# A change to a kernel

A Trainium2 kernel in raw Bass. Each change is traced through the code before it is run; then its result is given, and at the end why.

## The inputs

From the reference program:

~~~python
kernel_name = 'mk_xattn_ffn_d2_seqx_r4_1ce000'
~~~

The reference program's inputs, by name, type and shape:

~~~text
x: float32 [16, 128, 256]
ctx_1024: float32 [16, 128, 256]
L0_xattn_igate_kernel: float32 [768, 4]
L0_xattn_igate_bias: float32 [4]
L0_xattn_fgate_kernel: float32 [768, 4]
L0_xattn_fgate_bias: float32 [4]
L0_xattn_outnorm_scale: float32 [256]
L0_ffn_w_gate: float32 [768, 256]
L0_ffn_w_up: float32 [768, 256]
L0_ffn_w_down: float32 [256, 768]
L1_xattn_w_q: float32 [256, 256]
L1_xattn_b_q: float32 [256]
L1_xattn_w_k: float32 [256, 256]
L1_xattn_b_k: float32 [256]
L1_xattn_w_v: float32 [256, 256]
L1_xattn_b_v: float32 [256]
L1_xattn_w_o: float32 [256, 256]
L1_xattn_b_o: float32 [256]
L1_ffn_w_router: float32 [256, 8]
L1_ffn_wi: float32 [8, 256, 1024]
L1_ffn_wo: float32 [8, 1024, 256]
~~~

## The kernel

This version passes the check below. Parts that the changes do not touch are left out, as marked.

~~~python
from contextlib import ExitStack
import numpy as np
import concourse.bass as bass
from concourse import mybir
F32 = mybir.dt.float32
BF16 = mybir.dt.bfloat16
I32 = mybir.dt.int32
U32 = mybir.dt.uint32
I16 = mybir.dt.int16
U16 = mybir.dt.uint16
ALU = mybir.AluOpType
ACT = mybir.ActivationFunctionType
AX = mybir.AxisListType
P = 128
ROUND = 12582912.0
# ... lines 16 to 19 left out
def steps(eng, n, stages):
    deepest = max(lag for _, lag in stages)
    total = n + deepest
    first = deepest + 2
    turns = max(0, (n - first) // 2)
# ... lines 25 to 31 left out
    last = first + 2 * turns if turns else first
    for s in range(first):
        one(s)
    if turns:
        with eng.Fori(0, turns) as i:
            for d in range(2):
                for fn, lag in stages:
                    b = first + d - lag
# ... lines 40 to 48 left out
def at(t, b):
    if isinstance(b, int):
# ... lines 51 to 55 left out
def free_after(eng, sem, b, per=1):
    if isinstance(b, int) and b < 2:
        return
    eng.wait_ge(sem, (b - 1) * per)
def build(nc, A, out):
    x_d = A["x"].rearrange("b s d -> s b d")
    ctx_d = A["ctx_1024"].rearrange("b s d -> s b d")
    NB, S, D = A["x"].shape
# ... lines 64 to 66 left out
    FF = A["L0_ffn_w_gate"].shape[0]
    FT = FF // P
# ... lines 69 to 81 left out
    with ctx:
# ... lines 83 to 88 left out
        out_rows = out.rearrange("b s d -> (b s) d")
        ident = sb("ident", [P, P])
        ones = sb("ones", [P, P])
        tri = sb("tri", [P, P])
        stri = sb("stri", [P, P], BF16)
        onesb = sb("onesb", [P, P], BF16)
        cidx = sb("cidx", [P, NG, SELW], BF16)
        ids = sb("ids", [P, 2 * NB + WIDE], BF16)
        pidx = sb("pidx", [P, 2], I32)
        par = sb("par", [P, 2])
        pick = sb("pick", [P, 2], BF16)
        gb = sb("gb", [P, 2 * NH0])
        oscale = sb("oscale", [P, D])
        bv = sb("bv", [P, D])
        bo = sb("bo", [P, D])
        bq = sb("bq", [P, KD])
        bk = sb("bk", [P, KD])
        wrt_f = sb("wrt", [P, KD * NE + P])
        wrt = wrt_f[:, 0:KD * NE].rearrange("p (k e) -> p k e", k=KD)
        F3 = sb("F3", [P, 3072])
        T = F3[:, 0:512].rearrange("p (u d) -> p u d", u=2)
        XCT = F3[:, 512:1536].rearrange("p (u k n) -> p u k n", u=2, k=4)
        Cu = F3[:, 1536:2048].rearrange("p (u d) -> p u d", u=2)
        XC4 = [F3[:, o:o + 1024].rearrange("p (k n) -> p k n", k=KD) for o in (512, 2048)]
        wT = [sb("wTq", [P, KD, D])[:, :, :], F3[:, 2048:2560].rearrange("p (k d) -> p k d", k=KD),
              F3[:, 2560:3072].rearrange("p (k d) -> p k d", k=KD), sb("wTo", [P, KD, D])[:, :, :]]
        wupT = sb("wupT", [P, KD, FF])
        wgtT = sb("wgtT", [P, KD, FF])
        wdnT = sb("wdnT", [P, FT, D])
        X = sb("X", [P, NB, D])
        XIT = sb("XIT", [P, KD * NB * S])
        KT = sb("KT", [P, KD, NB * S])
        VW = NH1 * (DH1 + 1)
        Vf = sb("V", [P, NB * VW + WIDE])
        V = Vf[:, 0:NB * VW].rearrange("p (b h d) -> p b h d", b=NB, h=NH1)
        arena = sb("arena", [P, 2 * FT * NB * S])
        def view(o, *shape):
            n = int(np.prod(shape))
            names = "abcd"[:len(shape)]
            ap = arena[:, o:o + n]
            if len(shape) == 1:
                return ap
            kw = {names[k]: shape[k] for k in range(1, len(shape))}
            return ap.rearrange(f"p ({' '.join(names)}) -> p {' '.join(names)}", **kw)
        HALF = FT * NB * S
        U = view(0, FT, NB * S)
        G = view(HALF, FT, NB * S)
        HU = view(0, NB, NH0, DH0 + 1)
        HN = HU[:, :, :, 0:DH0]
        VUW = NH0 * (DH0 + 1)
        VUf = view(4160, NB * VUW + DH0)
        VU = VUf[:, 0:NB * VUW].rearrange("p (b h d) -> p b h d", b=NB, h=NH0)
        HD = view(8384, 2, NH0, P)
        HC = view(9408, 2, NH0, P)
        XL = view(0, NB, D)
        CX = view(HALF, NB, D)
        WN = view(HALF + 4096, 3, 1536)
        LN = view(HALF + 4096 + 4608, 4, KD, D)
        def tiles(buf, o, dt=F32):
            n = 2 * FT * P // (1 if dt == F32 else 2)
# ... lines 149 to 156 stand in the diff
        XITv = XIT[:, :].rearrange("p (k n) -> p k n", k=KD)
        PR = view(0, 2, NH1, P)
        PT = view(4096, 2, NH1, P)
        KM = view(8192, 2, KD, 2, P)
        AO = view(9728, 2, D)
        AT = view(10240, 2, KD, P)
        OS = view(10752, 2, 4, P)
        HT = view(0, 2, NFT, ROWS)
        XE = view(5120, 2, 3, RW)
        XET = view(6704, 2, KD, ROWS)
        YG = view(7984, 3, D)
        SEL = view(8752, 2 * NB * SELW // 2).bitcast(BF16).rearrange("p (u b c) -> p u b c", u=2, b=NB)
        XR = view(12160, NB, RW)
        YH = view(12160 - D, D)[0:SHORT]
        WI = view(16384, 2, KD, NF)
        WO = view(20480, 2, NFT, D)
        wgate = view(11568, 6, BLK)
        late_b = view(11824, P // 2).bitcast(BF16)
        ident_b = view(11888, P // 2).bitcast(BF16)
        ST = sb("ST", [P, NB * NH0, 6])
        mean = sb("mean", [P, NB * NH0])
        rstd = sb("rstd", [P, NB * NH0])
        s1 = sb("s1", [P, NB * NH0])
        s2 = sb("s2", [P, NB * NH0])
        s3 = sb("s3", [P, NB * NH0])
        var = sb("var", [P, NB * NH0])
        lnv = sb("lnv", [P, NB * NH0])
        yv = sb("yv", [P, NB * NH0])
        GA = view(HALF + 4096 + 4608 + 2048, NB, 2 * NH0)
        AG = sb("AG", [P, NB, 2 * NH0])
        lf = view(11248, NB, NH0)
        az = view(11312, NB, NH0)
        ez = view(11376, NB, NH0)
        Acol = view(11440, NB, NH0)
        aT = view(10864, P)[0:NB * NH0]
        mT = view(10992, P)[0:NB * NH0]
        zT = view(11120, P)[0:NB * NH0]
        nm = sb("nm", [P, NB, NH0])
        nmx = view(11504, NB, NH0)
        den = sb("den", [P, 2, NB * NH0])
        am = sb("am", [P, 2, 24])
        gm = sb("gm", [P, 2])
        gr = sb("gr", [2, 2])
        gd = sb("gd", [2, 2])
        sc = sb("sc", [P, 24])
        wam, wsc, winv = (view(10432 + 144 * n, 3, 48) for n in range(3))
        rm = sb("rm", [P, 2, NH1])
        rs = sb("rs", [P, 2, NH1])
        LG = XR[:, :, D:]
        r1 = sb("r1", [P, NB])
        gcol = sb("gcol", [P, 2, 3])
        token = sb("token", [P, NE, 3], U32)
        OHs = XIT[:, 0:128].bitcast(BF16)
        cum = XIT[:, 128:256].bitcast(BF16)
        tmp = XIT[:, 256:512].rearrange("p (g e k t) -> p g e k t", g=NG, e=NE, k=TOPK)
        OH = OHs.rearrange("p (g e k t) -> p k g t e", g=NG, e=NE, k=TOPK)
        q1 = XIT[:, 1280:1408].rearrange("p (b e) -> p b e", b=NB)
        rank8 = XIT[:, 1408:1536].rearrange("p (b e) -> p b e", b=NB)
        place = XIT[:, 1536:1664].rearrange("p (g e t) -> p g e t", g=NG, e=NE)
        segm = XIT[:, 1792:2048]
# ... lines 217 to 252 left out
        def F_b(t, b):
            return t[:, :, cols(b, P)]
        @block.sync
        def _(sp):
# ... lines 257 to 273 left out
            sp.dma_start(WN[:, 0, :].rearrange("p (t d) -> p t d", t=FT), A["L0_ffn_w_up"].rearrange("(t p) d -> p t d", p=P)).then_inc(s["wbig_in"], 16)
            sp.dma_start(WN[:, 1, :].rearrange("p (t d) -> p t d", t=FT), A["L0_ffn_w_gate"].rearrange("(t p) d -> p t d", p=P)).then_inc(s["wbig_in"], 16)
# ... lines 276 to 288 left out
            def weights_in(e, u, h):
                if isinstance(e, int) and e < 2:
                    sp.wait_ge(s["gm_ready"], 4)
                free_after(sp, s["h_done"], e, NFT)
                sp.dma_start(WI[:, u], A["L1_ffn_wi"][bass.ds(e, 1)].squeeze(0).rearrange("(k p) f -> p k f", p=P)).then_inc(s[f"wi_in{u}"], 16)
            def weights_out(e, u, h):
                free_after(sp, s["ec_done"], e, 3)
# ... lines 296 to 300 left out
            for q in range(XQ):
                sp.wait_ge(s["x3_ready"], 4 * q + 4)
                sp.dma_start(out.rearrange("b s d -> s b d")[:, 4 * q:4 * q + 4, :], X[:, 4 * q:4 * q + 4, :]).then_inc(s["x3_out"], 16)
            xr = xr_d.rearrange("(b p) d -> p b d", p=P)
            for q in range(XQ):
                sp.wait_ge(s["xr_ready"], 2 * q + 2)
                sp.dma_start(xr[:, 4 * q:4 * q + 4, 0:D], XR[:, 4 * q:4 * q + 4, 0:D]).then_inc(s["xr_out"], 16)
            sp.wait_ge(s["probs"], 1)
            sp.dma_start(xr[:, :, D:], LG[:, :, :]).then_inc(s["xr_out"], 16)
            def both(e, u, h):
                if isinstance(e, int) and e < 2:
                    return
                weights_in(e, u, h)
                weights_out(e, u, h)
            steps(sp, NE, [(both, 0)])
            sp.wait_ge(s["rows_out"], 16 * 3 * NE)
            sp.wait_ge(s["x3_out"], 16 * XQ)
        @block.gpsimd
        def _(pool):
            link = chain(pool, "pool_chain")
            nc.gpsimd.memset(ones[:, :], 1.0)
            nc.gpsimd.memset(onesb[:, :], 1.0)
            nc.gpsimd.memset(ids[:, :], 0.0)
            nc.gpsimd.memset(zT[:, :], 0.0)
            nc.gpsimd.memset(V[:, :, :, DH1:], 1.0)
            nc.gpsimd.memset(Vf[:, NB * VW:], 0.0)
            nc.gpsimd.memset(wgate[:, :, 2 * NH0:], 0.0)
            link(nc.gpsimd.memset(late_b[:, :], 0.0))
            link(nc.gpsimd.memset(stri[:, :], 0.0))
            nc.gpsimd.memset(wrt_f[:, KD * NE:], 0.0)
            nc.gpsimd.memset(VU[:, :, :, DH0:], 1.0)
            nc.gpsimd.memset(VUf[:, NB * VUW:], 0.0)
            link(nc.gpsimd.memset(ident[:, :], 0.0))
            nc.gpsimd.affine_select(out=ident[:, :], in_=ident[:, :], compare_op=ALU.not_equal, fill=1.0,
                                    base=0, pattern=[[-1, P]], channel_multiplier=1)
            nc.gpsimd.affine_select(out=tri[:, :], in_=ones[:, :], compare_op=ALU.is_ge, fill=0.0,
                                    base=0, pattern=[[1, P]], channel_multiplier=-1)
            nc.gpsimd.affine_select(out=stri[:, :], in_=stri[:, :], compare_op=ALU.is_gt, fill=-1.0,
                                    base=0, pattern=[[1, P]], channel_multiplier=-1)
            nc.gpsimd.affine_select(out=late_b[:, :], in_=late_b[:, :], compare_op=ALU.is_ge, fill=1e30,
                                    base=0, pattern=[[1, P]], channel_multiplier=-1)
            nc.gpsimd.iota(pidx[:, 0:1], pattern=[[0, 1]], base=0, channel_multiplier=1).then_inc(s["consts"], 1)
            def copy_v(b):
                c = CX[:, b, :].rearrange("p (h d) -> p h d", h=NH0)
                nc.gpsimd.tensor_tensor(VU[:, b, :, 0:DH0], c, ones[:, 0:DH0].unsqueeze(1).broadcast_to([P, NH0, DH0]), ALU.mult).then_inc(s["v_copied"], 1)
            pool.wait_ge(s["xln_ready"], NB // 4)
            for q in range(XQ):
                pool.wait_ge(s[f"c_in{q}"], 16)
                for b in range(4 * q, 4 * q + 4):
                    copy_v(b)
            def w_times(b, u, h):
                if b == 0:
                    pool.wait_ge(s["w_inv"], 1)
                nc.gpsimd.tensor_tensor(W_b(b), W_b(b), S_b(winv, b).unsqueeze(2).broadcast_to([P, WB, BLK]), ALU.mult).then_inc(s["w_in_steps"], 1)
            def w_scale(b, u, h):
                pool.wait_ge(s["w_rounded"], b + 1)
                nc.gpsimd.tensor_tensor(W_b(b), W_b(b), S_b(wsc, b).unsqueeze(2).broadcast_to([P, WB, BLK]), ALU.mult).then_inc(s["w_q"], 1)
            flat(NB, [(w_times, 0), (w_scale, 1)])
            pool.wait_ge(s["late_in"], 16 * 6)
            def h_scale(b, u, h):
                pool.wait_ge(s["h_normed"], b + 1)
# ... lines 362 to 367 stand in the diff
                    pool.wait_ge(s["k_kept"], 8)
                free_after(pool, s["scores"], b)
                for r in range(2):
                    last = nc.gpsimd.tensor_tensor(KM[:, u, :, r, :], KT[:, :, cols(b, P)], par[:, r:r + 1].unsqueeze(2).broadcast_to([P, KD, P]), ALU.mult)
                last.then_inc(s["km_ready"], 1)
            def add_bo(b, u, h):
                pool.wait_ge(s["xn3"], b + 1)
                nc.gpsimd.tensor_tensor(at(X, b), at(X, b), bo[:, :], ALU.add).then_inc(s["bo_added"], 1)
            steps(pool, NB, [(split_keys, 0), (add_bo, 0)])
            pool.wait_ge(s["scores"], NB)
            nc.gpsimd.iota(rank8[:, :, :], pattern=[[0, NB], [-1, NE]], base=NE, channel_multiplier=0,
                           allow_small_or_imprecise_dtypes=True)
            nc.gpsimd.iota(cidx_f[:, 0, 0:CAP], pattern=[[1, CAP]], base=1, channel_multiplier=0, allow_small_or_imprecise_dtypes=True)
            nc.gpsimd.memset(cidx_f[:, 0, CAP:], -1.0)
            nc.gpsimd.iota(cidx_f[:, 1, 0:P], pattern=[[1, P]], base=1, channel_multiplier=0, allow_small_or_imprecise_dtypes=True)
            nc.gpsimd.memset(cidx_f[:, 1, P:CAP], -1.0)
            nc.gpsimd.iota(cidx_f[:, 1, CAP:], pattern=[[1, SPARE]], base=P + 1, channel_multiplier=0, allow_small_or_imprecise_dtypes=True)
            nc.gpsimd.iota(ids_f[:, :, 0], pattern=[[P, NB]], base=-NB * P, channel_multiplier=0, allow_small_or_imprecise_dtypes=True)
            nc.gpsimd.iota(ids_f[:, :, 1], pattern=[[0, NB]], base=0, channel_multiplier=1, allow_small_or_imprecise_dtypes=True)
            link(nc.gpsimd.iota(segm[:, :], pattern=[[0, NG * NE], [1, TOPK * TG]], base=0,
                                channel_multiplier=0, allow_small_or_imprecise_dtypes=True))
            nc.gpsimd.tensor_scalar(segm[:, :], segm[:, :], 1.0, None, ALU.min).then_inc(s["tables"], 1)
            pool.wait_ge(s["xr_ready"], NB // 2)
            nc.gpsimd.memset(XE[:, :, :, :], 0.0)
            link(nc.gpsimd.memset(YG[:, :, :], 0.0))
            def indirect(e, c, dram, sbuf, gather):
                n = P if c < 2 else ROWS - 2 * P
                where = bass.IndirectOffsetOnAxis(ap=token[0:n, e, c:c + 1], axis=0)
                if gather:
                    return nc.gpsimd.indirect_dma_start(out=sbuf[0:n, c, :], out_offset=None, in_=dram, in_offset=where,
                                                        bounds_check=NB * S - 1, oob_is_err=False)
                return nc.gpsimd.indirect_dma_start(out=dram, out_offset=where, in_=sbuf[0:n, c, :], in_offset=None,
                                                    bounds_check=NB * S - 1, oob_is_err=False)
            pool.wait_ge(s["xr_out"], 16 * (XQ + 1))
            pool.wait_ge(s["x3_out"], 16 * XQ)
            def rows_in(e):
                pool.wait_ge(s["token_ready"], e + 1)
                if e >= 2:
                    pool.wait_ge(s["xe_tr"], e - 1)
                    pool.wait_ge(s["gcol_ready"], e - 1)
                for c in range(3):
                    indirect(e, c, xr_d, XE[:, e % 2], True).then_inc(s[f"xe_in{e % 2}"], 16)
            rows_in(0)
            for e in range(NE):
                if e + 1 < NE:
                    rows_in(e + 1)
                if e >= 1:
                    pool.wait_ge(s["rows_out"], 16 * 3 * e)
                for c in range(3):
                    indirect(e, c, out_rows, YG, True).then_inc(s["yg_in"], 16)
                for n, c in enumerate((2, 0, 1)):
                    pool.wait_ge(s["y_ready"], 3 * e + n + 1)
                    indirect(e, c, out_rows, YG, False).then_inc(s["rows_out"], 16)
        @block.scalar
        def _(act):
            link = chain(act, "act_chain")
            def rsqrt(k, n, lo=0):
                act.wait_ge(s["ln_var"], k + 1)
                link(nc.scalar.activation(lnv[:, lo:lo + n], var[:, lo:lo + n], ACT.Ln))
                nc.scalar.activation(yv[:, lo:lo + n], lnv[:, lo:lo + n], ACT.Exp, scale=-0.5).then_inc(s["ln_y"], 1)
            nc.scalar.preload_act_table_set("natural_log_exp_and_others")
            rsqrt(0, NB)
            def xt_keep(p):
                act.wait_ge(s["tx_done"], p + 1)
                nc.scalar.activation(XITv[:, :, 2 * p * P:(2 * p + 2) * P], ps[p % 2][:, :].rearrange("p (k n) -> p k n", k=KD), ACT.Copy, scale=0.125).then_inc(s["xt_ready"], 1)
            def ct_keep(p):
                act.wait_ge(s["tc_done"], p + 1)
                nc.scalar.activation(KT[:, :, 2 * p * P:(2 * p + 2) * P], ps[2 + p % 2][:, :].rearrange("p (k n) -> p k n", k=KD), ACT.Copy).then_inc(s["ct_ready"], 1)
# ... lines 436 to 442 left out
            link(nc.scalar.activation(ez[:, :, :], az[:, :, :], ACT.Exp, scale=-1.0))
            nc.scalar.activation(ez[:, :, :], ez[:, :, :], ACT.Ln, bias=1.0).then_inc(s["fgate_act"], 1)
            act.wait_ge(s["fgate_dve"], 5)
            nc.scalar.activation(nm[:, :, :], nmx[:, :, :], ACT.Exp, scale=-1.0).then_inc(s["fgate_act"], 1)
            def decay(b, u, h):
                act.wait_ge(s["mb_done"], b + 1)
                free_after(act, s["c_ready"], b)
                for n in range(NH0):
                    last = nc.scalar.activation(HD[:, u, 2 * (n % 2) + n // 2, :], ps[2 + u][:, n * P:(n + 1) * P], ACT.Exp,
                                                bias=AG[:, b, NH0 + n:NH0 + n + 1], scale=-1.0)
                last.then_inc(s["decay"], 1)
            def copy_u(b, u, h):
                act.wait_ge(s["av_done"], b + 1)
                nc.scalar.activation(at(HU, b), pC[:, u, 0:NH0 * (DH0 + 1)].rearrange("p (h d) -> p h d", h=NH0), ACT.Copy).then_inc(s["u_copied"], 1)
            for t in range(NB // 2 + 1):
                for b in (2 * t, 2 * t + 1):
                    if b < NB:
                        decay(b, b % 2, 0)
                for b in (2 * t - 2, 2 * t - 1):
                    if b >= 0:
                        copy_u(b, b % 2, 0)
            for i in range(2):
                n = W_ORDER[i]
                act.wait_ge(s["wtr_done"], i + 1)
                nc.scalar.activation(wT[n - 9], ps[2 + i % 2][:, :].rearrange("p (k c) -> p k c", k=2), ACT.Copy).then_inc(s["wtr_copied"], 1)
            rsqrt(1, NB * NH0)
            act.wait_ge(s["head_stat"], 1)
            def head_norm(b, u, h):
                for n in range(NH0 - 1):
                    last = nc.scalar.activation(at(HU, b)[:, n, 0:DH0], at(HU, b)[:, n, 0:DH0], ACT.Identity, scale=rstd[:, cols(b * NH0 + n, 1)], bias=s2[:, cols(b * NH0 + n, 1)])
                last.then_inc(s["h_normed"], 1)
            def keys(c):
                act.wait_ge(s["v_done"], 2 * c + 2)
                for e in range(KD):
                    nc.scalar.activation(KT[:, e, 512 * c:512 * c + 512], (pA, pB)[c % 2][:, e, :], ACT.Identity, bias=bk[:, e:e + 1]).then_inc(s["k_kept"], 1)
            def weights_copy(i):
                n = W_ORDER[i]
                if n < 9:
                    dst = (wupT, wgtT)[n // 3][:, :, :].rearrange("p k (g c) -> p k g c", g=3)[:, :, n % 3, :] if n < 6 else \
                        wdnT[:, 2 * (n - 6):2 * (n - 6) + 2, :]
                else:
                    dst = wT[n - 9]
                act.wait_ge(s["wtr_done"], i + 1)
                nc.scalar.activation(dst, ps[2 + i % 2][:, :].rearrange("p (k c) -> p k c", k=2), ACT.Copy).then_inc(s["wtr_copied"], 1)
            act.wait_ge(s["late_in"], 16 * 6)
            for b in range(NB):
                head_norm(b, b % 2, b // 2)
                if b == 3:
                    keys(0)
                if b == 9:
                    keys(1)
            keys(2)
            rsqrt(2, NB)
            keys(3)
            def copy_x(b):
                act.wait_ge(s["tr3_done"], b + 1)
                nc.scalar.activation(XITv[:, :, b * P:(b + 1) * P], ps[b % 2][:, 0:2 * P].rearrange("p (k n) -> p k n", k=2), ACT.Copy).then_inc(s["xit_ready"], 1)
            for b in range(NB):
                copy_x(b)
                if b % 3 != 2:
                    weights_copy(2 + b - b // 3)
            def evacuate(dst, name, c, f):
                act.wait_ge(s[f"{name}_done"], c * FT + f + 1)
                nc.scalar.activation(dst[:, f, cols(c, 512)], ps[2 + f][:, :], ACT.Copy).then_inc(s[f"{name}_out"], 1)
            def gate_chunk(c):
                for f in range(FT):
                    evacuate(G, "gate", c, f)
            gate_chunk(0)
            with act.Fori(1, 3) as c:
                gate_chunk(c)
            gate_chunk(3)
# ... lines 514 to 539 stand in the diff
                up_chunk(c)
            up_chunk(3)
            nc.scalar.preload_act_table_set("natural_log_exp_and_others")
            act.wait_ge(s["sc_up"], 1)
            def up_int(b, u, h):
                free_after(act, s["prod"], b)
                nc.scalar.activation(UI[:, u], F_b(U, b), ACT.Copy, scale=sc[:, 6:7]).then_inc(s["u_int"], 1)
            def g2_int(b, u, h):
                free_after(act, s["prod"], b)
                nc.scalar.activation(G2[:, u], F_b(G, b), ACT.Copy, scale=sc[:, 10:11]).then_inc(s["g2_int"], 1)
            steps(act, NB, [(up_int, 0), (g2_int, 0)])
            def xt_copy(p):
                act.wait_ge(s["c_tr"], p + 1)
                c = p // 2
                if c >= 2:
                    act.wait_ge(s["c_q"], 2 * c - 2)
                nc.scalar.activation(XC4[c % 2][:, :, (p % 2) * 2 * P:(p % 2 + 1) * 2 * P], ps[TURN_BANK[p]][:, :].rearrange("p (k n) -> p k n", k=KD), ACT.Copy).then_inc(s["c_xt"], 1)
            def q_out(c, e):
                act.wait_ge(s["c_q"], 2 * c + e + 1)
                nc.scalar.activation(XITv[:, e, 512 * c:512 * c + 512], ps[QUERY_BANK[c][e]][:, :], ACT.Identity, scale=0.25, bias=bq[:, e:e + 1]).then_inc(s["qt_ready"], 1)
            rsqrt(3, 8)
            xt_copy(0)
            xt_copy(1)
            rsqrt(4, 4, 8)
            xt_copy(2)
            q_out(0, 0)
            q_out(0, 1)
            xt_copy(3)
            def exps(b, u, e):
                act.wait_ge(s["s_sub"], 2 * b + e + 1)
                part = PR[:, u, e * NH1 // 2:(e + 1) * NH1 // 2, :]
                nc.scalar.activation(part, part, ACT.Exp).then_inc(s["p_ready"], 1)
            def os_copy(b, u):
                act.wait_ge(s["pv_done"], b + 1)
                free_after(act, s["o_tr"], b)
                nc.scalar.activation(OS[:, u], ps[5][:, :].rearrange("p (t n) -> p t n", t=4), ACT.Copy).then_inc(s["os_ready"], 1)
            def pt_copy(b, u, g):
                if g == 0:
                    free_after(act, s["pv_done"], b)
                act.wait_ge(s["pt_tr"], b * 4 + g + 1)
                nc.scalar.activation(PT[:, u, 4 * g:4 * g + 4, :], pC[:, BANK_OF[g], :].rearrange("p (k n) -> p k n", k=4), ACT.Copy).then_inc(s["pt_ready"], 1)
            def at_copy(b, u):
                act.wait_ge(s["a_tr"], b + 1)
                free_after(act, s["o_done"], b)
                nc.scalar.activation(AT[:, u], ps[4][:, 0:2 * P].rearrange("p (k n) -> p k n", k=2), ACT.Copy).then_inc(s["at_ready"], 1)
            def xt4(p):
                act.wait_ge(s["d_tr"], p + 1)
                nc.scalar.activation(KT[:, :, 2 * p * P:(2 * p + 2) * P], ps[p % 2][:, :].rearrange("p (k n) -> p k n", k=KD), ACT.Copy).then_inc(s["d_xt"], 1)
            def lt_copy():
                act.wait_ge(s["d_lg"], 1)
                nc.scalar.activation(XCT[:, 0].rearrange("p k n -> p (k n)"), ps[2][:, :], ACT.Copy).then_inc(s["d_lt"], 1)
            xt_copy(4)
            xt_copy(5)
            q_out(1, 0)
            q_out(1, 1)
            rsqrt(5, 4, 12)
            for t in range(NB + 4):
                x, y, o, a = t, t - 1, t - 2, t - 3
                if a >= 0 and a < NB:
                    at_copy(a, a % 2)
                if t == NB + 2:
                    xt4(1)
# ... lines 602 to 640 left out
            def xet(e, u, h):
                act.wait_ge(s["xe_tr"], e + 1)
                free_after(act, s["h_done"], e, NFT)
                for k in range(KD):
                    last = nc.scalar.activation(XET[:, u, k, :], ps[k][:, 0:ROWS], ACT.Copy)
                last.then_inc(s["xet_ready"], 1)
            def relu(e, u, h):
                free_after(act, s["ec_done"], e, 3)
# ... lines 649 to 653 left out
        def _(dve):
            link = chain(dve, "dve_chain")
            V_ = nc.vector
            def variances(n, N, factor=None, lo=0):
# ... lines 658 to 660 left out
                V_.tensor_tensor(s1[:, r], m0, m1, ALU.add)
                V_.tensor_tensor(s3[:, r], v0, v1, ALU.add)
                link(V_.tensor_tensor(s2[:, r], m0, m1, ALU.subtract))
                V_.tensor_scalar(mean[:, r], s1[:, r], 0.5, None, ALU.mult)
                V_.tensor_scalar(s3[:, r], s3[:, r], 1.0 / N, EPS if factor is None else 0.0, ALU.mult, ALU.add)
                link(V_.scalar_tensor_tensor(out=lnv[:, r], in0=s2[:, r], scalar=0.25, in1=s2[:, r], op0=ALU.mult, op1=ALU.mult))
                if factor is None:
                    V_.tensor_tensor(var[:, r], s3[:, r], lnv[:, r], ALU.add).then_inc(s["ln_var"], 1)
                else:
                    link(V_.tensor_tensor(s1[:, r], s3[:, r], lnv[:, r], ALU.add))
                    link(V_.tensor_tensor(s1[:, r], s1[:, r], factor, ALU.mult))
                    link(V_.tensor_tensor(s1[:, r], s1[:, r], factor, ALU.mult))
                    V_.tensor_scalar(var[:, r], s1[:, r], EPS, None, ALU.add).then_inc(s["ln_var"], 1)
            def inverse_roots(k, n, factor=None, lo=0):
# ... lines 675 to 678 left out
                link(V_.tensor_scalar(s1[:, r], s1[:, r], -0.5, 1.5, ALU.mult, ALU.add))
# ... lines 680 to 701 left out
            def gate_weights():
                g8 = wgate[:, :, 0:2 * NH0]
                dve.wait_ge(s["small_in"], 16 * 4)
                V_.tensor_tensor(g8[:, 2:4, :], g8[:, 2:4, :], g8[:, 4:6, :], ALU.add)
# ... lines 706 to 715 left out
            def gate_sum(c):
                dve.wait_ge(s["g_done"], c + 1)
                V_.tensor_reduce(GA[:, 4 * c:4 * c + 4, :], ps[6 + c % 2][:, :].rearrange("p (r k j) -> p r j k", r=4, k=4)[:, :, 0:2 * NH0, :], AX.X, ALU.add).then_inc(s["g_sum"], 1)
# ... lines 719 to 737 left out
            V_.tensor_tensor(GA[:, :, :], GA[:, :, :], gb[:, :].unsqueeze(1).broadcast_to([P, NB, 2 * NH0]), ALU.add).then_inc(s["ga_ready"], 1)
# ... lines 739 to 753 left out
            V_.tensor_tensor_scan(mT[:, :], zT[:, :], aT[:, :], -3e38, ALU.add, ALU.max).then_inc(s["fgate_dve"], 1)
# ... lines 755 to 759 left out
            V_.tensor_tensor(nmx[:, :, :], cs, AG[:, :, 0:NH0], ALU.add).then_inc(s["fgate_dve"], 1)
            dve.wait_ge(s["w_step"], 1)
            V_.reciprocal(winv[:, :, :], wsc[:, :, :]).then_inc(s["w_inv"], 1)
            def w_round(b):
                dve.wait_ge(s["w_in_steps"], b + 1)
                V_.tensor_scalar(W_b(b), W_b(b), ROUND, -ROUND, ALU.add, ALU.add).then_inc(s["w_rounded"], 1)
            def weigh(b, u, h):
                dve.wait_ge(s["qk_done"], b + 1)
                dve.wait_ge(s["decay"], b + 1)
                free_after(dve, s["av_done"], b)
# ... lines 770 to 793 left out
            link(V_.tensor_scalar(d[0], d[1], 1e-6, None, ALU.add))
# ... lines 795 to 799 left out
            def add_heads(b, u, h):
                dve.wait_ge(s["h_scaled"], b + 1)
                V_.tensor_tensor(at(X, b).rearrange("p (h d) -> p h d", h=NH0), at(X, b).rearrange("p (h d) -> p h d", h=NH0), at(HN, b), ALU.add).then_inc(s["x1_ready"], 1)
# ... lines 803 to 805 left out
            def values_kept(c):
                for i in range(2):
                    dve.wait_ge(s["v_done"], 2 * c + i + 1)
                    V_.tensor_tensor(V[:, 4 * c + 2 * i:4 * c + 2 * i + 2, :, 0:DH1], pC[:, i, :].rearrange("p (b h d) -> p b h d", b=2, h=NH1),
                                     bv[:, :].rearrange("p (h d) -> p h d", h=NH1).unsqueeze(1).broadcast_to([P, 2, NH1, DH1]), ALU.add).then_inc(s["v_kept"], 1)
            dve.wait_ge(s["late_in"], 16 * 6)
            for t in range(NB + 3):
                if t < NB:
                    last_head(t, t % 2, 0)
                if 2 <= t < NB + 2:
                    add_heads(t - 2, 0, 0)
                if 3 <= t:
                    stats2(t - 3, 0, 0)
                if t in (4, 10, 16):
                    values_kept(t // 6)
            dve.wait_ge(s["row_stats"], NB)
            moments(2, NB, D)
            def global_max(k, n):
                dve.wait_ge(s["gmT"], k + 1)
                link(V_.tensor_reduce(gr[0:n, 1:2], ps[5 if k == 3 else 0][0:n, 0:P], AX.X, ALU.max))
                V_.tensor_scalar(gd[0:n, 0:n], ident[0:n, 0:n], gr[0:n, 1:2], None, ALU.mult).then_inc(s["gr_ready"], 1)
                dve.wait_ge(s["gm_all"], k + 1)
            def xl(b, u, h):
                normed(at(XL, b), b).then_inc(s["xl_ready"], 1)
            def xl_max(b, u, h):
                dve.wait_ge(s["xl_ready"], b + 1)
                V_.tensor_reduce(am[:, 0, cols(b, 1)], at(XL, b), AX.X, ALU.max, apply_absolute_value=True).then_inc(s["xl_max"], 1)
            for t in range(NB + 1):
                if t < NB:
                    xl(t, 0, 0)
                if t >= 1:
                    xl_max(t - 1, 0, 0)
                if t == 4:
                    values_kept(3)
            dve.wait_ge(s["xl_max"], NB)
            V_.tensor_reduce(gm[:, 0:1], am[:, 0, 0:NB], AX.X, ALU.max).then_inc(s["gm_ready"], 1)
            global_max(0, 1)
            link(V_.tensor_scalar(sc[:, 0:1], ps[0][:, 256:257], 1.0 / QMAX, TINY, ALU.mult, ALU.max))
            link(V_.reciprocal(sc[:, 1:2], sc[:, 0:1]))
            def x_int(c):
                part = XITv[:, :, cols(c, 512)]
                V_.tensor_scalar(part, part, sc[:, 1:2], ROUND, ALU.mult, ALU.add).then_inc(s["offset"], 1)
                dve.wait_ge(s["offset"], c + 1)
                V_.tensor_scalar(part, part, -ROUND, QMAX, ALU.add, ALU.min).then_inc(s["xi_ready"], 1)
            def piece_max(t, name, c, f):
                dve.wait_ge(s[f"{name}_out"], c * FT + f + 1)
                V_.tensor_reduce(am[:, 0 if name == "gate" else 1, cols(c * FT + f, 1)], t[:, f, cols(c, 512)], AX.X, ALU.max,
                                 apply_absolute_value=True).then_inc(s[f"{name}_max"], 1)
            def gate_chunk(c):
                for f in range(FT):
                    piece_max(G, "gate", c, f)
                    if f == 0 and c < 3:
                        x_int(c + 1)
            dve.wait_ge(s["xit_ready"], NB)
            x_int(0)
            for c in range(4):
                gate_chunk(c)
            dve.wait_ge(s["gate_max"], 4 * FT)
            V_.tensor_reduce(gm[:, 0:1], am[:, 0, :], AX.X, ALU.max).then_inc(s["gm_ready"], 1)
            global_max(1, 1)
            link(V_.tensor_scalar(sc[:, 3:4], ps[0][:, 256:257], sc[:, 0:1], None, ALU.mult))
            link(V_.tensor_scalar(sc[:, 5:6], sc[:, 3:4], 1.0 / QMAX, TINY, ALU.mult, ALU.max))
# ... lines 868 to 887 stand in the diff
                piece_max(U, "up", c, 4)
                piece_max(U, "up", c, 5)
            up_chunk(0)
            with dve.Fori(1, 4) as c:
                up_chunk(c)
            gs_max(NB - 1)
            dve.wait_ge(s["gs_max"], NB)
            V_.tensor_reduce(gm[:, 0:1], am[:, 0, 0:NB], AX.X, ALU.max)
            V_.tensor_reduce(gm[:, 1:2], am[:, 1, :], AX.X, ALU.max).then_inc(s["gm_ready"], 1)
            global_max(2, 2)
            gs_all, up_all = ps[0][:, 256:257], ps[0][:, 257:258]
            link(V_.tensor_scalar(sc[:, 15:16], gs_all, sc[:, 14:15], 1.0 / QMAX, ALU.mult, ALU.mult))
            link(V_.tensor_scalar(sc[:, 2:3], up_all, sc[:, 0:1], 1.0 / QMAX, ALU.mult, ALU.mult))
            link(V_.tensor_scalar(sc[:, 15:16], sc[:, 15:16], TINY, None, ALU.max))
            link(V_.tensor_scalar(sc[:, 4:5], sc[:, 2:3], TINY, None, ALU.max))
            link(V_.reciprocal(sc[:, 16:17], sc[:, 15:16]))
            link(V_.reciprocal(sc[:, 8:9], sc[:, 4:5]))
            link(V_.tensor_scalar(sc[:, 10:11], sc[:, 16:17], sc[:, 14:15], None, ALU.mult))
            V_.tensor_scalar(sc[:, 6:7], sc[:, 8:9], sc[:, 0:1], None, ALU.mult).then_inc(s["sc_up"], 1)
            def product(b, u, h):
                dve.wait_ge(s["g2_int"], b + 1)
                dve.wait_ge(s["u_int"], b + 1)
                V_.tensor_tensor(F_b(U, b), UI[:, u], G2[:, u], ALU.mult).then_inc(s["prod"], 1)
            def product_max(b, u, h):
                dve.wait_ge(s["prod"], b + 1)
                V_.tensor_reduce(am[:, 0, cols(b, 1)], F_b(U, b), AX.XY, ALU.max, apply_absolute_value=True).then_inc(s["prod_max"], 1)
            steps(dve, NB, [(product_max, 1), (product, 0)])
            dve.wait_ge(s["prod_max"], NB)
            V_.tensor_reduce(gm[:, 0:1], am[:, 0, 0:NB], AX.X, ALU.max).then_inc(s["gm_ready"], 1)
            global_max(3, 1)
            link(V_.tensor_scalar(sc[:, 17:18], sc[:, 15:16], sc[:, 4:5], None, ALU.mult))
            link(V_.tensor_scalar(sc[:, 18:19], ps[5][:, 256:257], sc[:, 17:18], 1.0 / QMAX, ALU.mult, ALU.mult))
            link(V_.tensor_scalar(sc[:, 18:19], sc[:, 18:19], TINY, None, ALU.max))
            link(V_.reciprocal(sc[:, 19:20], sc[:, 18:19]))
            link(V_.tensor_scalar(sc[:, 13:14], sc[:, 19:20], sc[:, 17:18], None, ALU.mult))
            def o_int(b, u):
                V_.tensor_scalar(F_b(U, b), F_b(U, b), sc[:, 13:14], ROUND, ALU.mult, ALU.add).then_inc(s["offset"], 1)
                dve.wait_ge(s["offset"], 4 + b + 1)
                free_after(dve, s["down_done"], b)
                V_.tensor_scalar(OT[:, u], F_b(U, b), -ROUND, QMAX, ALU.add, ALU.min).then_inc(s["oi_ready"], 1)
            def residual(b, u):
                dve.wait_ge(s["down_done"], b + 1)
                V_.scalar_tensor_tensor(out=at(X, b), in0=ps[6 + u][:, 0:D], scalar=sc[:, 18:19], in1=at(X, b), op0=ALU.mult, op1=ALU.add).then_inc(s["x2_ready"], 1)
            def stats3(b):
                dve.wait_ge(s["x2_ready"], b + 1)
                V_.bn_stats(at(ST, b), at(X, b)).then_inc(s["row_stats"], 1)
            def norm3(p):
                if p >= 2:
                    dve.wait_ge(s["c_tr"], p - 1)
                for r in range(2):
                    normed(pair(p, r), 2 * p + r).then_inc(s["xn3"], 1)
            V_.tensor_scalar(bq[:, :], bq[:, :], 0.25, None, ALU.mult)
            for t in range(NB + 2):
                if t < NB:
                    o_int(t, t % 2)
                if 1 <= t < NB + 1:
                    residual(t - 1, (t - 1) % 2)
                if t >= 2:
                    stats3(t - 2)
                if t == 9:
                    dve.wait_ge(s["row_stats"], NB + 8)
# ... lines 949 to 960 left out
            def add_attn(b):
                dve.wait_ge(s["o_done"], b + 1)
                dve.wait_ge(s["bo_added"], b + 1)
                V_.tensor_tensor(at(X, b), ps[4][:, 2 * P:4 * P], at(X, b), ALU.add).then_inc(s["x3_ready"], 1)
# ... lines 965 to 967 left out
            def attn_out(b, u):
# ... lines 969 to 972 left out
                free_after(dve, s["a_tr"], b)
# ... lines 974 to 1025 left out
            link(V_.tensor_tensor(LW[:, 0:8, :].rearrange("p (c r) e -> p c r e", c=2), part[:, :, :, 1],
                                  LW[:, 0:8, :].rearrange("p (c r) e -> p c r e", c=2), ALU.add))
# ... lines 1028 to 1036 left out
            for k in range(TOPK):
# ... lines 1038 to 1042 left out
                first = V_.tensor_tensor(OH[:, k], by_row(q1[:, :, :]), by_row(per_e(r1[:, :])), ALU.is_equal)
                if k + 1 < TOPK:
                    link(first)
                    for g in range(NG):
                        rows = LW[:, g * TG:(g + 1) * TG, :]
                        last = V_.scalar_tensor_tensor(out=rows, in0=OH[:, k, g], scalar=-3e38, in1=rows, op0=ALU.mult, op1=ALU.add)
                    link(last)
                else:
                    first.then_inc(s["oh_ready"], 1)
            dve.wait_ge(s["oh_ready"], 1)
            V_.tensor_tensor_scan(cum[:, :], segm[:, :], OHs[:, :], 0.0, ALU.mult, ALU.add).then_inc(s["cum_ready"], 1)
            dve.wait_ge(s["lg_exp"], 1)
            link(V_.tensor_reduce(r1[:, :], LG[:, :, :], AX.X, ALU.add))
# ... lines 1056 to 1058 left out
            link(V_.scalar_tensor_tensor(out=tmp[:, :, :, :, :].rearrange("p g e k t -> p (g e k t)"), in0=ps[6][:, 0:TOPK * NB * NE], scalar=1.0, in1=OHs[:, :],
                                         op0=ALU.add, op1=ALU.mult))
            link(V_.tensor_tensor(place[:, :, :, :], tmp[:, :, :, 0, :], tmp[:, :, :, 1, :], ALU.add))
# ... lines 1062 to 1068 left out
            def number(e, u, h):
# ... lines 1070 to 1072 left out
                for n, c, c1 in ((P, 0, 2), (ROWS - 2 * P, 2, 3)):
                    last = V_.tensor_scalar(token[0:n, cols(e, 1), c:c1].squeeze(1), ps[7][0:n, NG * SELW + c:NG * SELW + c1], float(NB * S), None, ALU.add)
                last.then_inc(s["token_ready"], 1)
            def gate_column(e, u, h):
                dve.wait_ge(s[f"xe_in{u}"], 48 * (h + 1))
                free_after(dve, s["y_ready"], e, 3)
                V_.tensor_copy(gcol[:, u, :], XE[:, u, :, bass.ds(D + e, 1)].squeeze(2)).then_inc(s["gcol_ready"], 1)
            def add_rows(e, u, h):
# ... lines 1081 to 1085 left out
                V_.tensor_tensor(YH[:, :], ps[6][0:SHORT, 0:D], YH[:, :], ALU.add).then_inc(s["y_half"], 1)
                dve.wait_ge(s["y_half"], 2 * e + 2)
                V_.scalar_tensor_tensor(out=YG[0:SHORT, 2, :], in0=YH[:, :], scalar=gcol[0:SHORT, u, 2:3], in1=YG[0:SHORT, 2, :],
                                        op0=ALU.mult, op1=ALU.add).then_inc(s["y_ready"], 1)
                for c in range(2):
                    dve.wait_ge(s["ec_done"], e * 3 + c + 2)
                    V_.scalar_tensor_tensor(out=YG[:, c, :], in0=ps[4 + c][:, 0:D], scalar=gcol[:, u, c:c + 1], in1=YG[:, c, :],
                                            op0=ALU.mult, op1=ALU.add).then_inc(s["y_ready"], 1)
# ... lines 1094 to 1103 left out
        def _(pe):
# ... lines 1105 to 1161 left out
            def spread_max(b, u, h):
                free_after(pe, s["decay"], b)
# ... lines 1164 to 1177 left out
            def values0(b, u, h):
                pe.wait_ge(s["c_ready"], b + 1)
                free_after(pe, s["u_copied"], b)
# ... lines 1181 to 1263 left out
            def gate_chunk(c):
                pe.wait_ge(s["xi_ready"], c + 1)
                for f in range(FT):
                    if not (isinstance(c, int) and c == 0):
                        pe.wait_ge(s["gate_out"], (c - 1) * FT + f + 1)
# ... lines 1269 to 1273 left out
            def up_chunk(c):
                for f in range(FT):
                    if isinstance(c, int):
                        pe.wait_ge(s["gate_out"], 3 * FT + f + 1)
                    else:
                        pe.wait_ge(s["up_out"], (c - 1) * FT + f + 1)
                    product(wupT, "up", c, f)
# ... lines 1281 to 1285 left out
            pe.wait_ge(s["up_out"], 4 * FT)
# ... lines 1287 to 1290 left out
            def down(b, u):
                pe.wait_ge(s["oi_ready"], b + 1)
                free_after(pe, s["x2_ready"], b)
                for f in range(FT):
                    last = mm(ps[6 + u][:, 0:D], OT[:, u, f, :], wdnT[:, f, :], start=(f == 0), stop=(f == FT - 1))
# ... lines 1296 to 1500 left out
            def e_turn(e, u, h):
# ... lines 1502 to 1504 left out
                if not (isinstance(e, int) and e < 1):
# ... lines 1506 to 1511 left out
            def e_hidden(e, u, h):
                pe.wait_ge(s["xet_ready"], e + 1)
                pe.wait_ge(s[f"wi_in{u}"], (h + 1) * 16)
                for f in range(NFT):
                    early = 4 if e == 0 else 1
                    if f == early and e + 1 < NE:
                        e_tokens(e + 1)
                    if f == early + 2 and e + 1 < NE:
# ... lines 1520 to 1564 left out
~~~

## The check

Each version is built for the chip and then run in the instruction-level simulator with its race detector on. The run must end, and the outputs must be finite and agree with the reference within bounds. A version can fail by a data race, a semaphore race, a deadlock, NaN or inf, wrong values, a read of memory that it has not written, or a refusal by the build. The simulator fills memory that was never written with NaN and refuses most reads of bytes that still belong to an earlier tile. The race detector takes semaphore waits and drains, with what follows from them, as order. Queue order serves between TensorE's matmuls and transposes, except in the row-tile case below; on another engine it does not order a compute instruction's write after an earlier compute instruction's read, whatever the distance. It also counts as data races, when nothing orders them, two engines on one PSUM bank and 32-partition quadrant, reads included; two matmuls from different row tiles of one tiling mode into one bank and quadrant; and two Pool instructions in which different Q7 cores both read or both write the same 16 partitions, the cores being counted from each operand's start partition. A wait on an engine's compute instruction covers its earlier compute instructions. Most reads of SBUF or PSUM bytes last written under another tensor's name are refused, padding included.

## Change 1, to the kernel above

~~~diff
--- before.py
+++ after.py
@@ -149,8 +149,7 @@
             v = buf[:, o * FT * P:o * FT * P + n]
             return (v if dt == F32 else v.bitcast(dt)).rearrange("p (u f n) -> p u f n", u=2, f=FT)
         SG = tiles(F3, 0)
-        SI = tiles(F3, 2, U16)
-        GI = tiles(F3, 3, I16)
+        GI = F3[:, 1536:3072].bitcast(I16).rearrange("p (u f n) -> p u f n", u=4, f=FT)
         OT = view(HALF, 2, FT, P)
         G2 = tiles(XIT, 2, I16)
         UI = tiles(XIT, 3, I16)
@@ -362,6 +361,11 @@
                 pool.wait_ge(s["last_normed"], b + 1)
                 nc.gpsimd.tensor_tensor(at(HN, b), at(HN, b), oscale[:, :].rearrange("p (h d) -> p h d", h=NH0), ALU.mult).then_inc(s["h_scaled"], 1)
             steps(pool, NB, [(h_scale, 0)])
+            def sig_round(b, u):
+                pool.wait_ge(s["sig"], b + 1)
+                nc.gpsimd.tensor_scalar(SG[:, u], SG[:, u], 65536.0, ROUND, ALU.mult, ALU.add).then_inc(s["sig_int"], 1)
+            for b in range(NB):
+                sig_round(b, b % 2)
             def split_keys(b, u, h):
                 if isinstance(b, int) and b == 0:
                     pool.wait_ge(s["oi_ready"], NB)
@@ -514,26 +518,24 @@
             nc.scalar.preload_act_table(ACT.Sigmoid)
             act.wait_ge(s["sc_gate"], 1)
             def g_to_int(b, u):
-                free_after(act, s["gs_done"], b)
-                nc.scalar.activation(GI[:, u], F_b(G, b), ACT.Copy, scale=sc[:, 7:8]).then_inc(s["g_int0"], 1)
+                if not isinstance(b, int) or b >= 4:
+                    act.wait_ge(s["gs_done"], b - 3)
+                nc.scalar.activation(GI[:, u], F_b(G, b), ACT.Copy, scale=sc[:, 7:8]).then_inc(s["g_int"], 1)
+            def sigmoid(b, u, early):
+                act.wait_ge(s["g_int"], b + 1)
+                if not early:
+                    act.wait_ge(s["gs_done"], b - 1)
+                nc.scalar.activation(SG[:, u % 2], GI[:, u], ACT.Sigmoid, scale=sc[:, 5:6]).then_inc(s["sig"], 1)
             def up_chunk(c):
+                first = isinstance(c, int) and c == 0
+                final = isinstance(c, int) and c == 3
                 for f in range(FT):
-                    if f >= 4:
-                        evacuate(U, "up", c, f)
-                        continue
-                    b, u = 4 * c + f, f % 2
-                    early = isinstance(c, int) and c == 0 and f < 2
-                    act.wait_ge(s[f"g_int{u}"], 2 * c + f // 2 + 1)
-                    if not early:
-                        act.wait_ge(s["sig_int"], b - 1)
-                    nc.scalar.activation(SG[:, u], GI[:, u], ACT.Sigmoid, scale=sc[:, 5:6]).then_inc(s["sig"], 1)
+                    if f < 4:
+                        sigmoid(4 * c + f, f, first and f < 2)
                     evacuate(U, "up", c, f)
-                    if not early:
-                        act.wait_ge(s["gs_done"], b - 1)
-                    act.wait_ge(s["sig"], b + 1)
-                    nc.scalar.activation(SI[:, u], SG[:, u], ACT.Copy, scale=65536.0).then_inc(s["sig_int"], 1)
-                    if u == 1 and not (isinstance(c, int) and c == 3 and f == 3):
-                        g_to_int(b + 1, 1 - u)
+                    if f < 4 and not (final and f >= 2):
+                        g_to_int(4 * c + f + 2, (f + 2) % 4)
+            g_to_int(1, 1)
             g_to_int(0, 0)
             up_chunk(0)
             with act.Fori(1, 3) as c:
@@ -868,20 +870,15 @@
             link(V_.reciprocal(sc[:, 9:10], sc[:, 5:6]))
             link(V_.tensor_scalar(sc[:, 7:8], sc[:, 9:10], sc[:, 0:1], None, ALU.mult))
             V_.tensor_scalar(sc[:, 14:15], sc[:, 5:6], 1.0 / 65536.0, None, ALU.mult).then_inc(s["sc_gate"], 1)
-            def g_to_int(b, u):
-                free_after(dve, s["gs_done"], b)
-                V_.tensor_scalar(GI[:, u], F_b(G, b), sc[:, 7:8], None, ALU.mult).then_inc(s["g_int1"], 1)
             def gate_sig(b, u):
                 dve.wait_ge(s["sig_int"], b + 1)
-                V_.tensor_tensor(F_b(G, b), GI[:, u], SI[:, u], ALU.mult).then_inc(s["gs_done"], 1)
+                V_.scalar_tensor_tensor(out=F_b(G, b), in0=SG[:, u % 2], scalar=-ROUND, in1=GI[:, u], op0=ALU.add, op1=ALU.mult).then_inc(s["gs_done"], 1)
             def gs_max(b):
                 dve.wait_ge(s["gs_done"], b + 1)
                 V_.tensor_reduce(am[:, 0, cols(b, 1)], F_b(G, b), AX.XY, ALU.max, apply_absolute_value=True).then_inc(s["gs_max"], 1)
             def up_chunk(c):
                 for j in range(4):
-                    if j % 2 == 0:
-                        g_to_int(4 * c + j + 1, 1)
-                    gate_sig(4 * c + j, j % 2)
+                    gate_sig(4 * c + j, j)
                     if not (isinstance(c, int) and c == 0 and j < 1):
                         gs_max(4 * c + j - 1)
                     piece_max(U, "up", c, j)
~~~

### Trace

**Step 1. Inventory.**
- Hunk 1: `SI` is removed. `GI` becomes four int16 slots on `F3[:, 1536:3072]`. `SG` stays as two fp32 slots from offset 0.
- Hunk 2: Pool gains `sig_round(b, b % 2)` for all 16 blocks, after `h_scale` and before `split_keys`. It waits on `sig`, rewrites `SG` in place and increments `sig_int`.
- Hunk 3 (ScalarE): `g_to_int` writes `GI[:, u]`, increments one semaphore `g_int`, and waits on `gs_done` only for b >= 4. A new `sigmoid` waits on `g_int` and `gs_done` and writes `SG[:, u % 2]`. The copy into `SI` goes. The prologue is `g_to_int(1, 1)`, then `g_to_int(0, 0)`. Inside the chunk, the call is `g_to_int(4 * c + f + 2, (f + 2) % 4)`.
- Hunk 4 (VectorE): its own `g_to_int` goes. `gate_sig` becomes a `scalar_tensor_tensor` on `SG[:, u % 2]` and `GI[:, u]`. The chunk passes `j` as the slot.

**Step 2. Extents of the new views.** `F3[:, 1536:3072]` is 1536 fp32 words, so 3072 int16 elements. The `ps[2 + f]` banks and the WN views of 1536 = FT * 256 give FT = 6. Then 4 * 6 * 128 = 3072, which fits exactly. `SG` is 2 * 6 * 128 = 1536 words, 0 to 1535. The two meet at 1536 without overlap. The old `SI` and `GI` together covered 1536 to 3071, so no new byte of F3 is taken. The older contents in 2048:3072 are `wT[1]` and `wT[2]`. The key evacuation `keys(3)` follows `v_done` and precedes this phase on ScalarE, so the PE reads of the key and value weights that it covers are over.

**Step 3. Prologue and first trip on ScalarE.** Issue order after `act.wait_ge(s["sc_gate"], 1)`:
1. `g_to_int(1, 1)`: no wait, writes `GI[:, 1]`, `g_int` goes to 1.
2. `g_to_int(0, 0)`: no wait, writes `GI[:, 0]`, `g_int` goes to 2.
3. `sigmoid(0, 0, True)`: `act.wait_ge(s["g_int"], b + 1)` is a wait for 1, then it reads `GI[:, 0]`.

Which write does the value 1 stand for? The first increment belongs to the instruction that wrote slot 1. The write of slot 0 is the second increment. The wait therefore covers block 1's conversion and leaves block 0's conversion possibly still in flight when the sigmoid starts to read it.

**Step 4. Does anything else order that pair?** Between instruction 2 and instruction 3 stands only the wait on `g_int`. `early` is true, so the `gs_done` wait is skipped. There is no `link`, drain or intervening ACTIVATE. Is ScalarE's strict FIFO queue enough? The Trainium skill's VectorE page, on DRAIN, reports that a same-engine read-after-write with no semaphore can be read stale, gives a ScalarE case with an accumulator output as well, and says a semaphore is needed. The kernel's own practice agrees: `link` stands between `lnv` and its reader in `rsqrt`. Queue order on ScalarE is not among the orders the check accepts. The read of `GI[:, 0]` by the sigmoid is unordered with the write by `g_to_int(0, 0)`.

**Step 5. The other `g_int` counts.** After `sigmoid(0)` and its evacuation comes `g_to_int(2, 2)`, the third increment. `sigmoid(1)` waits for 2, which both prologue writes meet, so slot 1 is covered. `sigmoid(2)` waits for 3: the third increment is block 2. At f = 2, block 4 is the fifth increment, and `sigmoid(4)` waits for 5. For c = 1, f = 3 the call converts block 9 into slot (3 + 2) % 4 = 1, the tenth increment, and `sigmoid(9)` waits for 10. In the last chunk f = 0 and 1 convert 14 and 15, and f >= 2 stops, giving 16 in all. Only block 0 is miscounted.

**Step 6. Reuse of `GI` slots.** `g_to_int(4, 0)` waits for `gs_done` >= 1, so `gate_sig(0)` has finished reading slot 0. `gate_sig(0)` had waited for `sig_int` >= 1, which Pool raised after `sig` >= 1, so `sigmoid(0)`'s read is also behind it. Block 15 waits for 12, which is `gate_sig(11)` on slot 3. These waits close the reuse.

**Step 7. Reuse of `SG` slots.** `sigmoid(2)` waits for `gs_done` >= 1, the end of `gate_sig(0)` on slot 0. `sigmoid(9)` waits for 8, the end of `gate_sig(7)` on slot 1. Pool's write follows `sig` >= b + 1, and VectorE's read follows `sig_int` >= b + 1. All three parties on a slot are chained. Pool's in-place operation keeps each Q7 core on its own partitions, and both operands start at partition 0.

**Step 8. Can the new ring stall?** Pool reaches `sig_round(0)` after the `h_scale` loop, long before `split_keys` waits on `oi_ready`. On ScalarE, `g_to_int(4, 0)` at f = 2 needs `gate_sig(0)`, whose `sig` increment was issued at f = 0. `sigmoid(4)` needs `gs_done` >= 3, while VectorE goes through `piece_max(U, "up", c, 1)` first, which needs `up_out` 2, already issued. At f = 3, `g_to_int(5, 1)` needs 2. The last `gate_sig(15)` needs `sigmoid(15)` and Pool's sixteenth trip only. No cycle is found.

**Step 9. Values and legality.** Pool computes SG * 65536 + 12582912, which rounds to an integer in fp32, and `gate_sig` adds -12582912 and multiplies by `GI`. The result equals the former integer product, apart from the former uint16 limit at 65536. All operands are in SBUF, and `SG` and `GI` start in the same quadrant. `g_to_int` reads `F_b(G, b)` before `gate_sig` overwrites it, and `sig_int` covers that through `sig`. The declarations of the semaphores are in left-out lines, so `g_int`'s existence cannot be read.

**Step 10. Weighing.** The one fault met is the read of `GI[:, 0]` in `sigmoid(0)`: its threshold of 1 is fulfilled by block 1's conversion, since the prologue issues block 1 before block 0. The missing order exists on every schedule, and the race detector should report it before wrong numbers matter. It is a data race rather than a semaphore race, because the increments come from one engine in a fixed order. The forecast is a data race between the second `g_to_int` and the first sigmoid.

Verdict before the run: it fails with a data race (chance of passing: 5 in 100).

### Result

The version failed with a data race.

~~~text
RaceCondition: Single-core race (core 0)
READ(F3) without proper synchronization with prior op WRITE(F3) which is Activation instruction #216, but this READ is only synchronized with Activation instructions through #215.
Prior Instruction I-1059 : ACT Activation out=[dt.int16@F3_set+3072:[[6144, 128], [1, 768]]] in=[dt.float32@arena_set+12288:[[24576, 128], [2048, 6], [1, 128]], 0, dt.float32@sc_set+7:[[24, 128], [1, 1]], 0] func=ActivationFunctionType.Copy  update:S[g_int]++1
Current Instruction I-1061 : ACT Activation wait:S[g_int]>=1 out=[dt.float32@F3_set:[[3072, 128], [1, 768]]] in=[dt.int16@F3_set+3072:[[6144, 128], [1, 768]], 0, dt.float32@sc_set+5:[[24, 128], [1, 1]], 0] func=ActivationFunctionType.Sigmoid  update:S[sig]++1
~~~

## Trying a fix

Steps 3 and 4 found this fault. Activation #216, I-1059, is `g_to_int(0, 0)` writing `F3` at int16 offset 3072; the sigmoid I-1061 reads it after `g_int` >= 1, which only #215, `g_to_int(1, 1)`, has to meet. The repair makes increment b + 1 belong to block b, so the prologue order is swapped.

~~~diff
--- before.py
+++ after.py
@@ -536,6 +536,6 @@
                     if f < 4 and not (final and f >= 2):
                         g_to_int(4 * c + f + 2, (f + 2) % 4)
+            g_to_int(0, 0)
             g_to_int(1, 1)
-            g_to_int(0, 0)
             up_chunk(0)
             with act.Fori(1, 3) as c:
~~~

With block 0 converted first, its increment meets the wait for 1, and block 1's is the second, which `sigmoid(1)` waits for. Later calls already run in block order, up to 16. No count total or space changes. The remaining risk is a fault that the first race hid, in the slot reuse of `SG` or `GI`, in the loop form of the slots, or in Pool's in-place rounding; the waits recounted in steps 6 to 8 hold. Chance of passing: 88 in 100.

The patched version passed the check.

The run confirms that the swapped prologue removes the race and that the check reports no second fault; the patched version was not run on a chip. The patch cures the fault: `sigmoid(0)` now waits for the conversion that it reads. It adds no wait and gives up no part of the change, since blocks 0 and 1 write different slots.

## Why change 1 failed

The rule comes from the check: a read needs a wait or a drain that covers the write, even on one engine such as ScalarE, and a count raised by one engine's compute instructions stands for the increments in issue order. Before the change each slot had its own semaphore, `g_int0` raised by ScalarE and `g_int1` by VectorE. The wait of block 0 therefore could be met by its own conversion alone, whatever the order of the two.

A chip could be harmed. The Trainium skill's VectorE page reports stale same-engine reads measured on trn2, including a ScalarE accumulator output read by the next op. The output here is a plain tensor, which the sigmoid reads from its start in the order in which it was written, and this pair was not run on a chip, so the harm is inferred.

The trace in hindsight. Steps 3 and 4 decided it, naming the very pair, counts and slot in the message.

Step 4 overstates one phrase: the VectorE page "says a semaphore is needed". It says that a semaphore, one intervening DVE op or strict ordering each remove the stale read, and that AWS's compiler treats such a read as needing a semaphore. Here no wait covers the write and no instruction stands between, so the finding holds.

Step 5's counts held. Step 9 left the existence of `g_int` open; the message prints `S[g_int]`. The patched version's pass bears out the slot reuse, the ring's progress and the values of steps 6 to 9, for the simulator only.

To carry over. When per-slot semaphores are merged into one counter, check that the producers are issued in the order in which the consumers count, prologue included, since a wait for b + 1 covers block b only if block b made increment b + 1 or an earlier one.
